# A change to a kernel

A Trainium2 kernel in Tile for eight cores. Each change is traced through the code before it is run; then its result is given, and at the end why.

## The inputs

From the reference program:

~~~python
kernel_name = 'mk_adaln_d1_jaxref_r4_1bcd97'
~~~

The reference program's inputs, by name, type and shape, before any split over the cores:

~~~text
L0_attn_x: bfloat16 [4, 1024, 256]
L0_attn_Wq_w: bfloat16 [256, 256]
L0_attn_Wq_b: bfloat16 [256]
L0_attn_Wk_w: bfloat16 [256, 256]
L0_attn_Wk_b: bfloat16 [256]
L0_attn_Wv_w: bfloat16 [256, 256]
L0_attn_Wv_b: bfloat16 [256]
L0_attn_Wo_w: bfloat16 [256, 256]
L0_attn_Wo_b: bfloat16 [256]
L0_ffn_cond: bfloat16 [4, 1024, 128]
L0_ffn_mask: bfloat16 [4, 1024]
L0_ffn_W_shared: bfloat16 [256, 256]
L0_ffn_W_expert: bfloat16 [256, 256]
L0_ffn_W_gate: bfloat16 [256, 7]
L0_ffn_bias: bfloat16 [256]
L0_c: bfloat16 [4, 256]
L0_wmod: bfloat16 [256, 1536]
~~~

## The kernel

This version passes the check below. Lines that stand in the diff are not repeated here, as marked.

~~~python
# ... lines 1 to 9 stand in the diff
        "L0_c": (("core_a", "core_b"), None),
    }
def kernel(tc, ins, outs):
    nc = tc.nc
# ... lines 14 to 30 stand in the diff
        W = {"q": ins["L0_attn_Wq_w"], "k": ins["L0_attn_Wk_w"], "v": ins["L0_attn_Wv_w"],
# ... lines 32 to 327 stand in the diff
            cc.remote_dma_broadcast_einops(every[t][:], fin[t][:], remote_sem=cc.sems[t], repeat="R p f -> S p R f")
# ... lines 329 to 355 stand in the diff
~~~

## The check

Each version is built for the chip and then run in the instruction-level simulator with its race detector on. The run must end, and the outputs must be finite and agree with the reference within bounds. A version can fail by a data race, a semaphore race, a deadlock, NaN or inf, wrong values, a read of memory that it has not written, or a refusal by the build. The simulator fills memory that was never written with NaN and refuses most reads of bytes that still belong to an earlier tile. Tile gives a tile its slot at its first write; tiles of one tag take their slots in the order in which the code first writes them, while other ready work may be reordered; a deadlock over slots is found when the kernel is built. The race detector takes semaphore waits and drains, with what follows from them, as order. Queue order serves between TensorE's matmuls and transposes, except in the row-tile case below; on another engine it does not order a compute instruction's write after an earlier compute instruction's read, whatever the distance. It also counts as data races, when nothing orders them, two engines on one PSUM bank and 32-partition quadrant, reads included; two matmuls from different row tiles of one tiling mode into one bank and quadrant; and two Pool instructions in which different Q7 cores both read or both write the same 16 partitions, the cores being counted from each operand's start partition. A wait on an engine's compute instruction covers its earlier compute instructions. Most reads of SBUF or PSUM bytes last written under another tensor's name are refused, padding included.

## Change 1, to the kernel above

~~~diff
--- before.py
+++ after.py
@@ -1,9 +1,12 @@
 from concourse import bass, mybir
+from contextlib import ExitStack
 BF = mybir.dt.bfloat16
 F32 = mybir.dt.float32
+U32 = mybir.dt.uint32
 ALU = mybir.AluOpType
 ACT = mybir.ActivationFunctionType
 AX = mybir.AxisListType
+ET = mybir.EngineType
 def input_shard_spec():
     return {
         "L0_attn_x": (("core_a", "core_b"), None, None),
@@ -14,17 +17,22 @@
     x = ins["L0_attn_x"]
     out = outs[0]
     D, T, NT, H, S = 256, 1024, 4, 16, 16
+    mm = nc.tensor.matmul
     pid = nc.partition_id()
     h = pid % 2
-    from contextlib import ExitStack
     with ExitStack() as ctx:
         cst = ctx.enter_context(tc.sbuf_pool(name="cst", bufs=1))
         wk = ctx.enter_context(tc.sbuf_pool(name="wk", bufs=2))
+        pP = ctx.enter_context(tc.sbuf_pool(name="pP", bufs=4))
         psS = ctx.enter_context(tc.psum_pool(name="psS", bufs=2))
         psO = ctx.enter_context(tc.psum_pool(name="psO", bufs=1))
         psM = ctx.enter_context(tc.psum_pool(name="psM", bufs=1))
+        def newS():
+            return psS.tile([128, 3, 512], F32, name="s", tag="s")
+        def newM():
+            return psM.tile([128, 512], F32, name="m", tag="m")
         xs = cst.tile([128, 8, D], BF, name="xs")
-        rows = cst.tile([12, 128], BF, name="rows")
+        rows = cst.tile([10, 128], BF, name="rows")
         w_nat = {n: cst.tile([128, 2, D], BF, name="n" + n) for n in ("q", "k", "v", "o", "s", "e")}
         wmod = cst.tile([128, 2, 6 * D], BF, name="wmod")
         xo = cst.tile([128, NT, D], BF, name="xo")
@@ -32,296 +40,309 @@
              "o": ins["L0_attn_Wo_w"], "s": ins["L0_ffn_W_shared"], "e": ins["L0_ffn_W_expert"]}
         xv = x[:].rearrange("o (j p) d -> p (o j) d", p=128)
         wmv = ins["L0_wmod"][:].rearrange("(c p) e -> p c e", p=128)
+        bias_src = [ins["L0_c"][:].rearrange("o (r f) -> (o r) f", r=2)] + [
+            ins[n][:].rearrange("(r f) -> r f", r=2)
+            for n in ("L0_attn_Wq_b", "L0_attn_Wv_b", "L0_attn_Wo_b", "L0_ffn_bias")]
+        CC, BQ, BV, BO, FB = 0, 2, 4, 6, 8
         def ldw(eng, n):
             eng.dma_start(out=w_nat[n][:], in_=W[n][:].rearrange("(c p) d -> p c d", p=128))
+        def ldr(eng, k):
+            eng.dma_start(out=rows[2 * k:2 * k + 2, :], in_=bias_src[k])
+        ldr(nc.scalar, 0)
         nc.sync.dma_start(out=xs[:, 0:2, :], in_=xv[:, 0:2, :])
-        nc.scalar.dma_start(out=rows[10:12, :], in_=ins["L0_c"][:].rearrange("o (r f) -> (o r) f", r=2))
         nc.scalar.dma_start(out=wmod[:, :, 0:512], in_=wmv[:, :, 0:512])
         ldw(nc.sync, "k")
         ldw(nc.sync, "q")
-        for i, n in enumerate(("L0_attn_Wq_b", "L0_attn_Wk_b", "L0_attn_Wv_b", "L0_attn_Wo_b", "L0_ffn_bias")):
-            nc.gpsimd.dma_start(out=rows[2 * i:2 * i + 2, :], in_=ins[n][:].rearrange("(r f) -> r f", r=2))
         nc.sync.dma_start(out=xs[:, 2:4, :], in_=xv[:, 2:4, :])
+        for k in range(1, 5):
+            ldr(nc.gpsimd, k)
         ldw(nc.sync, "v")
         nc.sync.dma_start(out=xs[:, 4:8, :], in_=xv[:, 4:8, :])
+        nc.sync.dma_start(out=wmod[:, :, 512:1536], in_=wmv[:, :, 512:1536])
         ldw(nc.sync, "o")
-        nc.sync.dma_start(out=wmod[:, :, 512:1536], in_=wmv[:, :, 512:1536])
         ldw(nc.sync, "s")
         ldw(nc.sync, "e")
         xov = x[:].rearrange("o (t p h) d -> p (o t) h d", p=128, h=2)
         nc.sync.dma_start(out=xo[:].rearrange("p t (h d) -> p t h d", h=1), in_=xov[:, :, bass.ds(h, 1), :])
         ident = cst.tile([128, 128], BF, name="ident")
-        nc.gpsimd.memset(ident[:], 0.0)
+        nc.vector.memset(ident[:], 0.0)
+        eoe = cst.tile([128, 3, 64], BF, name="eoe")
+        nc.vector.memset(eoe[:], 0.0)
+        hm8 = cst.tile([128, 8], BF, name="hm8")
+        nc.vector.memset(hm8[:], 1.0)
+        mfull = cst.tile([128, 65], BF, name="mfull")
+        nc.vector.memset(mfull[:], 1.0)
         nc.gpsimd.affine_select(out=ident[:], in_=ident[:], compare_op=ALU.not_equal, fill=1.0, base=0,
                                 pattern=[[-1, 128]], channel_multiplier=1)
-        swap = cst.tile([128, 128], BF, name="swap")
-        nc.gpsimd.tensor_copy(swap[:, 0:64], ident[:, 64:128])
-        nc.gpsimd.tensor_copy(swap[:, 64:128], ident[:, 0:64])
-        eoe = cst.tile([128, 3, 64], BF, name="eoe")
-        nc.gpsimd.memset(eoe[:], 0.0)
-        for k in range(3):
-            nc.gpsimd.affine_select(out=eoe[:, k, :], in_=eoe[:, k, :], compare_op=ALU.not_equal, fill=1.0,
-                                    base=-(k % 2), pattern=[[-2, 64]], channel_multiplier=1)
-        perm = cst.tile([128, 128], BF, name="perm")
-        nc.vector.tensor_copy(perm[:], eoe[:].rearrange("p a b -> p (a b)")[:, bass.ds(h * 64, 128)])
-        mfull = cst.tile([128, 65], BF, name="mfull")
-        nc.gpsimd.memset(mfull[:], 1.0)
+        nc.gpsimd.affine_select(out=eoe[:, 0:2, :], in_=eoe[:, 0:2, :], compare_op=ALU.not_equal, fill=1.0,
+                                base=0, pattern=[[-1, 2], [-2, 64]], channel_multiplier=1)
+        nc.gpsimd.affine_select(out=hm8[:], in_=hm8[:], compare_op=ALU.is_ge, fill=0.0, base=0,
+                                pattern=[[-16, 8]], channel_multiplier=1)
+        nc.gpsimd.affine_select(out=hm8[:], in_=hm8[:], compare_op=ALU.is_ge, fill=0.0, base=15,
+                                pattern=[[16, 8]], channel_multiplier=-1)
         nc.gpsimd.affine_select(out=mfull[0:64, 0:64], in_=mfull[0:64, 0:64], compare_op=ALU.is_ge, fill=0.0, base=0,
                                 pattern=[[1, 64]], channel_multiplier=-1)
         nc.gpsimd.affine_select(out=mfull[64:128, :], in_=mfull[64:128, :], compare_op=ALU.is_ge, fill=0.0, base=-1,
                                 pattern=[[1, 65]], channel_multiplier=-1)
-        mask = cst.tile([128, 2, 64], BF, name="mask")
-        for k in range(2):
-            nc.vector.tensor_copy(mask[0:64, k, :], mfull[0:64, 0:64])
-            nc.vector.tensor_copy(mask[64:128, k, :], mfull[64:128, bass.ds(h, 64)])
-        par = cst.tile([128, 2], F32, name="par")
-        pw = cst.tile([128, 4, 2, 16], F32, name="pw")
-        nc.gpsimd.memset(pw[:], 0.0)
-        nc.gpsimd.affine_select(out=pw[:], in_=pw[:], compare_op=ALU.not_equal, fill=1.0, base=0,
-                                pattern=[[-32, 4], [-16, 2], [-1, 16]], channel_multiplier=1)
-        nc.vector.tensor_reduce(out=par[:], in_=pw[:].rearrange("p r a s -> p a r s"), axis=AX.XY, op=ALU.add)
-        mhalf = cst.tile([128, 2], F32, name="mhalf")
-        nc.gpsimd.memset(mhalf[:], -0.5)
+        vaug = cst.tile([128, 8, H, S + 1], BF, name="vaug")
+        nc.gpsimd.memset(vaug[:, :, :, S:S + 1], 1.0)
+        swap = cst.tile([128, 128], BF, name="swap")
+        nc.gpsimd.tensor_copy(swap[:, 0:64], ident[:, 64:128])
+        nc.gpsimd.tensor_copy(swap[:, 64:128], ident[:, 0:64])
         ones = cst.tile([128, 128], BF, name="ones")
         nc.gpsimd.memset(ones[:], 1.0)
-        vaug = cst.tile([128, 8, H, S + 1], BF, name="vaug")
-        nc.gpsimd.memset(vaug[:], 1.0)
-        pF = [None] + [cst.tile([128, 8, t, 512], BF, name=f"pF{t}") for t in range(1, NT)]
-        pD = [cst.tile([128, H, 256], BF, name=f"pD{t}") for t in range(NT)]
+        pL = [cst.tile([128, H, 128], BF, name=f"pL{t}") for t in range(NT)]
         for t in range(NT):
-            nc.gpsimd.memset(pD[t][:, :, 192:256], 0.0)
-        mm = nc.tensor.matmul
-        ps = psM.tile([128, 512], F32, name="ps", tag="m")
-        mm(ps[:, 0:12], lhsT=rows[:], rhs=ident[0:12, 0:12], start=True, stop=True)
-        cols = cst.tile([128, 12], F32, name="cols")
-        nc.vector.tensor_copy(cols[:], ps[:, 0:12])
-        BQ, BK, BV, BO, FB, CC = 0, 2, 4, 6, 8, 10
-        sg = cst.tile([128, 2], F32, name="sg")
-        nc.scalar.activation(sg[:], cols[:, CC:CC + 2], ACT.Exp, scale=-1.0)
-        nc.vector.tensor_scalar_add(sg[:], sg[:], 1.0)
-        nc.vector.reciprocal(sg[:], sg[:])
-        sil = cst.tile([128, 2], BF, name="sil")
-        nc.vector.tensor_tensor(out=sil[:], in0=sg[:], in1=cols[:, CC:CC + 2], op=ALU.mult)
+            nc.vector.memset(pL[t][:].bitcast(U32)[:, :, 32:64], 0)
+        perm = cst.tile([128, 128], BF, name="perm")
+        nc.vector.tensor_copy(eoe[:, 2, :], eoe[:, 0, :])
+        nc.vector.tensor_copy(perm[:], eoe[:].rearrange("p a b -> p (a b)")[:, bass.ds(h * 64, 128)])
+        mask = cst.tile([128, 64], BF, name="mask")
+        hm = cst.tile([128, 8, 128], BF, name="hm")
+        hT = cst.tile([128, 2, T], BF, name="hT")
+        kT = cst.tile([128, 2, T], BF, name="kT")
+        qP = [cst.tile([128, 2, 8, 128], BF, name=f"qP{t}") for t in range(NT)]
+        wT = {n: cst.tile([128, 2, D], BF, name="t" + n) for n in ("q", "k", "v", "o", "f", "q0", "v0", "f0")}
         mod = cst.tile([128, 12], F32, name="mod")
         SA, CA, GA, SB, CB, GB = 0, 2, 4, 6, 8, 10
-        def modulate(lo, hi):
-            ps = psM.tile([128, 512], F32, name="ps", tag="m")
-            for m in range(lo, hi):
-                for kc in range(2):
-                    mm(ps[:, m:m + 1], lhsT=wmod[:, kc, m * 128:(m + 1) * 128], rhs=sil[:, kc:kc + 1],
-                       start=(kc == 0), stop=(kc == 1))
-            nc.vector.tensor_copy(mod[:, lo:hi], ps[:, lo:hi])
-        modulate(0, 4)
-        nc.vector.tensor_scalar_add(mod[:, CA:CA + 2], mod[:, CA:CA + 2], 1.0)
-        bqm = cst.tile([128, 2, 2], F32, name="bqm")
-        for a in range(2):
-            nc.vector.tensor_scalar(out=bqm[:, a, :], in0=cols[:, BQ:BQ + 2], scalar1=par[:, a:a + 1], scalar2=None,
-                                    op0=ALU.mult)
-        wT = {n: cst.tile([128, 2, D], BF, name="t" + n) for n in ("q", "k", "v", "o", "f")}
-        def wtrans(dst, src, pool=psM, tag="m"):
-            p = pool.tile([128, 512], F32, name="ps", tag=tag)
+        flat = "p a b -> p (a b)"
+        def stats(src, n):
+            st = wk.tile([128, 2, 6], F32, name="st")
+            mv = wk.tile([128, 2, 2], F32, name="mv")
+            for i in range(n):
+                nc.vector.bn_stats(out=st[:, i, :], in_=src(i))
+                nc.vector.bn_aggr(out=mv[:, i, :], in_=st[:, i, :])
+            rs = wk.tile([128, 2], F32, name="rs")
+            nc.gpsimd.tensor_scalar(out=rs[:, 0:n], in0=mv[:, 0:n, 1], scalar1=1e-5, scalar2=-0.5,
+                                    op0=ALU.add, op1=ALU.pow)
+            return mv, rs
+        xh = [None] * NT
+        def normalize(eng, t):
+            mv, rs = stats(lambda i: xs[:, 2 * t + 1 - i, :], 2)
+            xh[t] = wk.tile([128, 2, D], BF, name="xh", bufs=3)
+            for i in range(2):
+                eng.tensor_scalar(out=xh[t][:, i, :], in0=xs[:, 2 * t + 1 - i, :], scalar1=mv[:, i, 0:1],
+                                  scalar2=rs[:, i:i + 1], op0=ALU.subtract, op1=ALU.mult)
+        def wtrans(p, src):
             for dc in range(2):
                 for ec in range(2):
                     mm(p[:, dc * 256 + ec * 128: dc * 256 + ec * 128 + 128],
                        lhsT=src[:, ec, dc * 128:(dc + 1) * 128], rhs=ident[:], start=True, stop=True)
-            nc.scalar.copy(dst[:].rearrange("p a b -> p (a b)"), p[:])
-        wtrans(wT["k"], w_nat["k"])
-        wtrans(wT["q"], w_nat["q"])
-        wtrans(wT["v"], w_nat["v"])
-        hT = cst.tile([128, 2, T], BF, name="hT")
-        kT = [cst.tile([128, T], BF, name=f"kT{e}") for e in range(2)]
-        qP = [cst.tile([128, NT, 2, 2, 64], BF, name=f"qP{e}") for e in range(2)]
-        def ln_stats(src, n):
-            st = wk.tile([128, 2, 6], F32, name="st")
-            mv = wk.tile([128, 2, 2], F32, name="mv")
-            for i in range(n):
-                nc.vector.bn_stats(out=st[:, i, :], in_=src(i))
-            for i in range(n):
-                nc.vector.bn_aggr(out=mv[:, i, :], in_=st[:, i, :])
-            ve = wk.tile([128, 2], F32, name="ve")
-            nc.vector.tensor_scalar_add(ve[:, 0:n], mv[:, 0:n, 1], 1e-5)
-            rs = wk.tile([128, 2], F32, name="rs")
-            nc.gpsimd.tensor_tensor(out=rs[:, 0:n], in0=ve[:, 0:n], in1=mhalf[:, 0:n], op=ALU.pow)
-            return mv, rs
-        def stage(t):
-            mv, rs = ln_stats(lambda i: xs[:, 2 * t + i, :], 2)
-            xh = wk.tile([128, 2, D], BF, name="xh")
+        def tposeT(t, p):
             for i in range(2):
-                nc.vector.tensor_scalar(out=xh[:, i, :], in0=xs[:, 2 * t + i, :], scalar1=mv[:, i, 0:1],
-                                        scalar2=rs[:, i:i + 1], op0=ALU.subtract, op1=ALU.mult)
-            ps = psM.tile([128, 512], F32, name="ps", tag="m")
-            for i in range(2):
-                for kc in range(2):
-                    mm(ps[:, kc * 256 + i * 128: kc * 256 + i * 128 + 128],
-                       lhsT=xh[:, i, kc * 128:(kc + 1) * 128], rhs=perm[:], start=True, stop=True)
-            tk = slice(t * 256, (t + 1) * 256)
-            for kc in range(2):
-                nc.vector.tensor_scalar(out=hT[:, kc, tk], in0=ps[:, kc * 256:(kc + 1) * 256],
-                                        scalar1=mod[:, CA + kc:CA + kc + 1], scalar2=mod[:, SA + kc:SA + kc + 1],
-                                        op0=ALU.mult, op1=ALU.add)
-            ps = psM.tile([128, 512], F32, name="ps", tag="m")
+                for kc in range(2):
+                    mm(p[:, kc * 256 + i * 128: kc * 256 + i * 128 + 128],
+                       lhsT=xh[t][:, i, kc * 128:(kc + 1) * 128], rhs=perm[:], start=True, stop=True)
+        def proj_k(t, p):
             for et in range(2):
                 for kc in range(2):
-                    mm(ps[:, et * 256:(et + 1) * 256], lhsT=wT["k"][:, kc, et * 128:(et + 1) * 128],
-                       rhs=hT[:, kc, tk], start=(kc == 0), stop=(kc == 1))
-            for et in range(2):
-                nc.vector.tensor_scalar_add(kT[et][:, tk], ps[:, et * 256:(et + 1) * 256], cols[:, BK + et:BK + et + 1])
-            ps = psM.tile([128, 512], F32, name="ps", tag="m")
+                    mm(p[:, et * 256:(et + 1) * 256], lhsT=wT["k"][:, kc, et * 128:(et + 1) * 128],
+                       rhs=hT[:, kc, t * 256:(t + 1) * 256], start=(kc == 0), stop=(kc == 1))
+        def proj_q(t, p):
             hq = hT[:].rearrange("p c (j n) -> p c j n", n=128)
             for et in range(2):
-                for s in range(2):
-                    for kc in range(2):
-                        mm(ps[:, et * 128 + s * 64:et * 128 + s * 64 + 64], lhsT=wT["q"][:, kc, et * 128:(et + 1) * 128],
-                           rhs=hq[:, kc, 2 * t + 1 - s, 0:64], start=(kc == 0), stop=(kc == 1))
+                for kc in range(2):
+                    mm(p[:, et * 128:(et + 1) * 128], lhsT=wT["q"][:, kc, et * 128:(et + 1) * 128],
+                       rhs=hq[:, kc, 2 * t:2 * t + 2, 0:64], start=(kc == 0), stop=(kc == 1))
+        def proj_v(t, p):
+            for i in range(2):
+                for kc in range(2):
+                    mm(p[:, i * 256:(i + 1) * 256], lhsT=hT[:, kc, (2 * t + i) * 128:(2 * t + i + 1) * 128],
+                       rhs=wT["v"][:, kc, :], start=(kc == 0), stop=(kc == 1))
+        def evac_h(t, p, eng=None):
+            nc.vector.tensor_copy(hT[:, :, t * 256:(t + 1) * 256], p[:].rearrange("p (c n) -> p c n", c=2))
+        def evac_k(t, p):
+            nc.vector.tensor_copy(kT[:, :, t * 256:(t + 1) * 256], p[:].rearrange("p (c n) -> p c n", c=2))
+        def evac_v(t, p):
+            nc.vector.tensor_copy(vaug[:, 2 * t:2 * t + 2, :, 0:S],
+                                  p[:].rearrange("p (j h s) -> p j h s", j=2, h=H))
+        def evac_q(t, p, pool_expand):
+            qb = wk.tile([128, 2, 128], BF, name="qb")
             for et in range(2):
-                for a in range(2):
-                    nc.vector.tensor_scalar(out=qP[et][:, t, a, :, :],
-                                            in0=ps[:, et * 128:(et + 1) * 128].rearrange("p (s i) -> p s i", s=2),
-                                            scalar1=par[:, a:a + 1], scalar2=bqm[:, a, et:et + 1],
+                nc.vector.tensor_scalar_add(qb[:, et, :], p[:, et * 128:(et + 1) * 128], bqs[:, et:et + 1])
+                if not pool_expand:
+                    nc.vector.tensor_tensor(out=qP[t][:, et, :, :], in0=qb[:, et, :].unsqueeze(1).broadcast_to([128, 8, 128]),
+                                            in1=hm[:], op=ALU.mult)
+            if pool_expand:
+                for hd in range(8):
+                    nc.gpsimd.tensor_scalar(out=qP[t][:, :, hd, :], in0=qb[:], scalar1=hmf[:, hd:hd + 1], scalar2=0.0,
                                             op0=ALU.mult, op1=ALU.add)
-            ps = psM.tile([128, 512], F32, name="ps", tag="m")
-            for i in range(2):
-                for kc in range(2):
-                    mm(ps[:, i * 256:(i + 1) * 256], lhsT=hT[:, kc, (2 * t + i) * 128:(2 * t + i + 1) * 128],
-                       rhs=wT["v"][:, kc, :], start=(kc == 0), stop=(kc == 1))
-            nc.vector.tensor_copy(vaug[:, 2 * t:2 * t + 2, :, 0:S],
-                                  ps[:].rearrange("p (j h s) -> p j h s", j=2, h=H))
+        banks = []
+        for t in range(NT):
+            banks += [(t, "E", 2 * t + 1, g) for g in range(4)]
+            banks += [(t, "L", 2 * t, g) for g in range(2)]
+            banks += [(t, "F", c, g) for c in range(2 * t) for g in range(4)]
+        units = [banks[k:k + 3] for k in range(0, len(banks), 3)]
+        NU = len(units)
+        last_of = {b[0]: b for b in banks}
+        first_of = {}
+        for b in banks:
+            first_of.setdefault(b[0], b)
         def qk(u):
-            t, kind, items = u
-            st = psS.tile([128, 3, 512], F32, name="s", tag="s")
-            for n, (p, b) in enumerate(items):
-                et, r = p // 4, p % 4
-                R = slice(32 * r, 32 * r + 32)
-                qv = qP[et][R, t, :, :, :].rearrange("p a s i -> p a (s i)")
-                for i in range(2):
-                    j = 2 * b + i
-                    lw = kT[et][R, j * 128:(j + 1) * 128]
-                    if kind == "F":
-                        mm(st[:, n, i * 256:(i + 1) * 256], lhsT=lw, rhs=qv.rearrange("p a n -> p (a n)"), start=True, stop=True,
-                           tile_position=(32 * r, 0))
-                    else:
-                        sd = st[:, n, 0:384].rearrange("p (a c) -> p a c", a=2)
-                        if i == 0:
-                            mm(sd[:, :, 0:128], lhsT=lw, rhs=qv, start=True, stop=True, tile_position=(32 * r, 0))
-                        else:
-                            mm(sd[:, :, 128:192], lhsT=lw, rhs=qv[:, :, 0:64], start=True, stop=True,
-                               tile_position=(32 * r, 0))
+            st = newS()
+            for n, (t, kind, c, g) in enumerate(u):
+                if kind == "L":
+                    et, rhs = g, qP[t][:, g, :, 0:64]
+                else:
+                    et, rhs = g // 2, qP[t][:, g // 2, (g % 2) * 4:(g % 2) * 4 + 4, :]
+                mm(st[:, n, :], lhsT=kT[:, et, c * 128:(c + 1) * 128], rhs=rhs, start=True, stop=True)
             return st
         def expo(u, st):
-            t, kind, items = u
-            n = len(items)
-            p0, b0 = items[0]
-            if kind == "F":
-                f0 = b0 * 8 + p0
-                dst = pF[t][:].rearrange("p a b f -> p (a b) f")[:, f0:f0 + n, :]
-                nc.scalar.activation(dst, st[:, 0:n, :], ACT.Exp, scale=1.0 / 16.0)
-            else:
-                hs = slice(2 * p0, 2 * p0 + 2 * n)
-                dst = pD[t][:, hs, 0:192].rearrange("p (n a) c -> p n a c", a=2)
-                nc.scalar.activation(dst, st[:, 0:n, 0:384].rearrange("p n (a c) -> p n a c", a=2), ACT.Exp,
-                                     scale=1.0 / 16.0)
-                mv = pD[t][:, hs, 64:192]
-                nc.vector.tensor_tensor(out=mv, in0=mv,
-                                        in1=mask[:].rearrange("p a b -> p (a b)").unsqueeze(1).broadcast_to([128, 2 * n, 128]),
-                                        op=ALU.mult)
-        def pv(u, ot, first, last):
-            t, kind, items = u
-            for (p, b) in items:
-                for i in range(2):
-                    j = 2 * b + i
-                    for a in range(2):
-                        hd = 2 * p + a
-                        if kind == "F":
-                            base = pF[t][:].rearrange("p a b f -> p (a b) f")[:, b * 8 + p, :]
-                            lw = base[:, i * 256 + a * 128:i * 256 + a * 128 + 128]
-                        else:
-                            lw = pD[t][:, hd, i * 128:(i + 1) * 128]
-                        mm(ot[:, hd * 17:(hd + 1) * 17], lhsT=lw, rhs=vaug[:, j, hd, :],
-                           start=(first and (p, i, a) == (items[0][0], 0, 0)),
-                           stop=(last and (p, b, i, a) == (*items[-1], 1, 1)),
-                           skip_group_check=True)
-        def units(t):
-            us = []
-            for g in ((0, 1, 2), (3, 4, 5), (6, 7)):
-                us.append((t, "D", [(p, t) for p in g]))
-            fl = [(p, b) for b in range(t) for p in range(8)]
-            k = 0
-            while k < len(fl):
-                rem = len(fl) - k
-                n = 2 if rem in (2, 4) else min(3, rem)
-                us.append((t, "F", fl[k:k + n]))
-                k += n
-            return us
-        def prep_tail():
+            pt = pP.tile([128, 3, 4, 128], BF, name="p")
+            n = 0
+            while n < 3:
+                m = n
+                while m < 3 and (u[m][1] == "L") == (u[n][1] == "L") and (u[n][1] != "L" or u[m][0] == u[n][0]):
+                    m += 1
+                if u[n][1] == "L":
+                    g0, g1 = u[n][3], u[m - 1][3] + 1
+                    nc.scalar.activation(pL[u[n][0]][:, 8 * g0:8 * g1, 0:64],
+                                         st[:, n:m, :].rearrange("p n (h c) -> p (n h) c", c=64), ACT.Exp, scale=1.0 / 16.0)
+                else:
+                    nc.scalar.activation(pt[:, n:m, :, :].rearrange("p n h c -> p n (h c)"), st[:, n:m, :], ACT.Exp,
+                                         scale=1.0 / 16.0)
+                n = m
+            return pt
+        def masks(u, pt):
+            ne = [n for n in range(3) if u[n][1] == "E"]
+            if ne:
+                v = pt[:, ne[0]:ne[-1] + 1, :, 64:128].rearrange("p n h c -> p (n h) c")
+                nc.vector.tensor_tensor(out=v, in0=v, in1=mask[:].unsqueeze(1).broadcast_to([128, 4 * len(ne), 64]), op=ALU.mult)
+            nl = [n for n in range(3) if u[n][1] == "L"]
+            if nl:
+                t, g0, g1 = u[nl[0]][0], u[nl[0]][3], u[nl[-1]][3] + 1
+                v = pL[t][:, 8 * g0:8 * g1, 0:64]
+                nc.vector.tensor_tensor(out=v, in0=v, in1=mask[:].unsqueeze(1).broadcast_to([128, 8 * (g1 - g0), 64]), op=ALU.mult)
+        ots = {}
+        def pv(u, pt):
+            done = []
+            for n, b in enumerate(u):
+                t, kind, c, g = b
+                if t not in ots:
+                    ots[t] = psO.tile([128, 512], F32, name="o", tag="o")
+                heads = range(8 * g, 8 * g + 8) if kind == "L" else range(4 * g, 4 * g + 4)
+                for a, hd in enumerate(heads):
+                    lw = pL[t][:, hd, :] if kind == "L" else pt[:, n, a, :]
+                    mm(ots[t][:, hd * 17:(hd + 1) * 17], lhsT=lw, rhs=vaug[:, c, hd, :],
+                       start=(b == first_of[t] and a == 0), stop=(b == last_of[t] and hd == heads[-1]),
+                       skip_group_check=True)
+                if b == last_of[t]:
+                    done.append(t)
+            return done
+        fbb = cst.tile([128, D], F32, name="fbb")
+        xb = cst.tile([128, NT, D], F32, name="xb")
+        rowb = cst.tile([128, D], F32, name="rowb")
+        fin = [cst.tile([128, D], BF, name=f"fin{t}") for t in range(NT)]
+        every = [cst.tile([128, 8, D], BF, name=f"every{t}") for t in range(NT)]
+        def modulate(lo, hi):
+            p = newM()
+            for m in range(lo, hi):
+                for kc in range(2):
+                    mm(p[:, m:m + 1], lhsT=wmod[:, kc, m * 128:(m + 1) * 128], rhs=sil[:, kc:kc + 1],
+                       start=(kc == 0), stop=(kc == 1))
+            nc.vector.tensor_scalar(out=mod[:, lo:hi], in0=p[:, lo:hi], scalar1=0.5, scalar2=None, op0=ALU.mult)
+        wog = cst.tile([128, 2, D], BF, name="wog")
+        wfg = cst.tile([128, 2, D], BF, name="wfg")
+        wse = cst.tile([128, 2, D], F32, name="wse")
+        bb = cst.tile([128, 4], F32, name="bb")
+        rep = cst.tile([128, 4, 128], BF, name="rep")
+        dg = cst.tile([128, 4, 128], BF, name="dg")
+        def P1():
             modulate(4, 12)
-            nc.vector.tensor_scalar_add(mod[:, CB:CB + 2], mod[:, CB:CB + 2], 1.0)
-            for g in (GA, GB):
-                sgn = wk.tile([128, 2], F32, name="sgn")
-                nc.vector.tensor_scalar(out=sgn[:], in0=mod[:, g:g + 2], scalar1=0.0, scalar2=2.0, op0=ALU.is_ge, op1=ALU.mult)
-                nc.vector.tensor_scalar_add(sgn[:], sgn[:], -1.0)
-                nc.vector.tensor_tensor(out=mod[:, g:g + 2], in0=mod[:, g:g + 2], in1=sgn[:], op=ALU.mult)
-                nc.vector.scalar_tensor_tensor(out=mod[:, g:g + 2], in0=mod[:, g:g + 2], scalar=0.25, in1=sgn[:],
-                                               op0=ALU.max, op1=ALU.mult)
-            wog = wk.tile([128, 2, D], BF, name="wog")
+            nc.gpsimd.tensor_tensor(out=wse[:], in0=w_nat["s"][:], in1=w_nat["e"][:], op=ALU.add)
+            sgn = wk.tile([128, 2, 2], F32, name="sgn")
+            gv = mod[:, GA:12].rearrange("p (a b) -> p a b", b=2)[:, 0::3, :]
+            e = nc.vector
+            e.tensor_scalar(out=sgn[:], in0=gv, scalar1=0.0, scalar2=2.0, op0=ALU.is_ge, op1=ALU.mult)
+            e.tensor_scalar(out=sgn[:], in0=sgn[:], scalar1=-1.0, scalar2=None, op0=ALU.add)
+            e.tensor_tensor(out=gv, in0=gv, in1=sgn[:], op=ALU.mult)
+            e.scalar_tensor_tensor(out=gv, in0=gv, scalar=0.25, in1=sgn[:], op0=ALU.max, op1=ALU.mult)
+            e.tensor_scalar(out=mod[:, CB:CB + 2], in0=mod[:, CB:CB + 2], scalar1=1.0, scalar2=None, op0=ALU.add)
             for ec in range(2):
                 nc.gpsimd.tensor_scalar(out=wog[:, ec, :], in0=w_nat["o"][:, ec, :], scalar1=mod[:, GA + ec:GA + ec + 1],
                                         scalar2=0.0, op0=ALU.mult, op1=ALU.add)
-            wtrans(wT["o"], wog)
-            wse = wk.tile([128, 2, D], F32, name="wse")
-            nc.gpsimd.tensor_tensor(out=wse[:], in0=w_nat["s"][:], in1=w_nat["e"][:], op=ALU.add)
-            wfg = wk.tile([128, 2, D], BF, name="wfg")
             for ec in range(2):
                 nc.gpsimd.tensor_scalar(out=wfg[:, ec, :], in0=wse[:, ec, :], scalar1=mod[:, GB + ec:GB + ec + 1],
                                         scalar2=0.0, op0=ALU.mult, op1=ALU.add)
-            wtrans(wT["f"], wfg)
-            bb = cst.tile([128, 4], F32, name="bb")
-            nc.vector.tensor_tensor(out=bb[:, 0:2], in0=mod[:, GA:GA + 2], in1=cols[:, BO:BO + 2], op=ALU.mult)
-            nc.vector.tensor_tensor(out=bb[:, 2:4], in0=mod[:, GB:GB + 2], in1=cols[:, FB:FB + 2], op=ALU.mult)
-            dg = wk.tile([128, 4, 128], BF, name="dg")
+            e.tensor_tensor(out=bb[:, 0:2], in0=mod[:, GA:GA + 2], in1=cols[:, BO:BO + 2], op=ALU.mult)
+            e.tensor_tensor(out=bb[:, 2:4], in0=mod[:, GB:GB + 2], in1=cols[:, FB:FB + 2], op=ALU.mult)
             for k in range(4):
                 nc.gpsimd.tensor_scalar(out=dg[:, k, :], in0=ident[:], scalar1=bb[:, k:k + 1], scalar2=0.0,
                                         op0=ALU.mult, op1=ALU.add)
-            ps = psM.tile([128, 512], F32, name="ps", tag="m")
-            mm(ps[:], lhsT=ones[:], rhs=dg[:].rearrange("p a b -> p (a b)"), start=True, stop=True)
-            fbb = cst.tile([128, D], F32, name="fbb")
-            xb = cst.tile([128, NT, D], F32, name="xb")
-            nc.vector.tensor_copy(fbb[:], ps[:, 256:512])
-            nc.vector.tensor_tensor(out=xb[:], in0=xo[:], in1=ps[:, 0:256].unsqueeze(1).broadcast_to([128, NT, D]), op=ALU.add)
-            return fbb, xb
+            for k in range(4):
+                src = bvs[:, k:k + 1] if k < 2 else mod[:, SB + k - 2:SB + k - 1]
+                nc.gpsimd.tensor_scalar(out=rep[:, k, :], in0=ones[:], scalar1=src, scalar2=0.0, op0=ALU.mult, op1=ALU.add)
+        def P2():
+            p = newM()
+            wtrans(p, wog)
+            nc.vector.tensor_copy(wT["o"][:].rearrange(flat), p[:])
+        def P3():
+            p = newM()
+            wtrans(p, wfg)
+            nc.vector.tensor_copy(wT["f0"][:].rearrange(flat), p[:])
+            for kc in range(2):
+                nc.gpsimd.tensor_scalar(out=wT["f"][:, kc, :], in0=wT["f0"][:, kc, :], scalar1=mod[:, CB + kc:CB + kc + 1],
+                                        scalar2=0.0, op0=ALU.mult, op1=ALU.add)
+        def P4():
+            p = newM()
+            for k, w in ((0, "o"), (1, "f0")):
+                o = p[:, k * 256:(k + 1) * 256]
+                mm(o, lhsT=ones[:], rhs=dg[:, 2 * k:2 * k + 2, :].rearrange(flat), start=True, stop=False)
+                for kc in range(2):
+                    mm(o, lhsT=rep[:, 2 * k + kc, :], rhs=wT[w][:, kc, :], start=False, stop=(kc == 1))
+            nc.vector.tensor_copy(rowb[:], p[:, 0:256])
+            nc.vector.tensor_copy(fbb[:], p[:, 256:512])
+            for t in range(NT):
+                nc.gpsimd.tensor_tensor(out=xb[:, t, :], in0=xo[:, t, :], in1=rowb[:], op=ALU.add)
+        tl = {}
+        def tail0(t):
+            ot = ots[t]
+            ov = ot[:, 0:272].rearrange("p (h s) -> p h s", s=17)
+            ri = wk.tile([128, H], F32, name="ri")
+            nc.vector.reciprocal(ri[:], ov[:, :, 16])
+            on = wk.tile([128, D], BF, name="on", bufs=3)
+            nc.vector.tensor_tensor(out=on[:].rearrange("p (h s) -> p h s", s=16), in0=ov[:, :, 0:16],
+                                    in1=ri[:].unsqueeze(2).broadcast_to([128, H, 16]), op=ALU.mult)
+            tl[t] = on
         def transpose2(src, idm):
-            p = psM.tile([128, 512], F32, name="ps", tag="m")
+            p = newM()
             for c in range(2):
                 mm(p[:, c * 128:(c + 1) * 128], lhsT=src[:, c * 128:(c + 1) * 128], rhs=idm[:], start=True, stop=True)
             return p
-        def tail(t, ot, fbb, xb, cc, fin, every):
-            ov = ot[:, 0:272].rearrange("p (h s) -> p h s", s=17)
-            ri = wk.tile([128, H], F32, name="ri")
-            nc.vector.reciprocal(ri[:], ov[:, :, 16])
-            on = wk.tile([128, D], BF, name="on")
-            nc.vector.tensor_tensor(out=on[:].rearrange("p (h s) -> p h s", s=16), in0=ov[:, :, 0:16],
-                                    in1=ri[:].unsqueeze(2).broadcast_to([128, H, 16]), op=ALU.mult)
-            p = transpose2(on, swap)
+        def copy(t, o, i):
+            (nc.scalar.copy if t == NT - 1 else nc.vector.tensor_copy)(o, i)
+        def tail1(t):
+            p = transpose2(tl[t], swap)
             oT = wk.tile([128, 2, 128], BF, name="oT")
-            for c in range(2):
-                nc.vector.tensor_scalar_add(oT[:, c, :], p[:, c * 128:(c + 1) * 128], cols[:, BV + c:BV + c + 1])
-            p = psM.tile([128, 512], F32, name="ps", tag="m")
+            copy(t, oT[:].rearrange(flat), p[:, 0:256])
+            tl[t] = oT
+        def tail2(t):
+            oT = tl[t]
+            p = newM()
             for c in range(2):
                 mm(p[:, 0:256], lhsT=oT[:, c, :], rhs=wT["o"][:, c, :], start=(c == 0), stop=(c == 1))
             x1 = wk.tile([128, D], F32, name="x1")
             nc.vector.tensor_tensor(out=x1[:], in0=p[:, 0:256], in1=xb[:, t, :], op=ALU.add)
+            mv, rs = stats(lambda i: x1[:], 1)
             x1b = wk.tile([128, D], F32, name="x1b")
+            h2 = wk.tile([128, D], BF, name="h2")
+            if t < NT - 1:
+                nc.gpsimd.tensor_scalar(out=h2[:], in0=x1[:], scalar1=mv[:, 0, 0:1], scalar2=rs[:, 0:1],
+                                        op0=ALU.subtract, op1=ALU.mult)
+            else:
+                nc.vector.tensor_scalar(out=h2[:], in0=x1[:], scalar1=mv[:, 0, 0:1], scalar2=rs[:, 0:1],
+                                        op0=ALU.subtract, op1=ALU.mult)
             nc.gpsimd.tensor_tensor(out=x1b[:], in0=x1[:], in1=fbb[:], op=ALU.add)
-            mv, rs = ln_stats(lambda i: x1[:], 1)
-            h2 = wk.tile([128, D], BF, name="h2")
-            nc.vector.tensor_scalar(out=h2[:], in0=x1[:], scalar1=mv[:, 0, 0:1], scalar2=rs[:, 0:1],
-                                    op0=ALU.subtract, op1=ALU.mult)
+            tl[t] = (h2, x1b)
+        def tail3(t):
+            h2, x1b = tl[t]
             p = transpose2(h2, ident)
             hT2 = wk.tile([128, 2, 128], BF, name="hT2")
-            for c in range(2):
-                nc.vector.tensor_scalar(out=hT2[:, c, :], in0=p[:, c * 128:(c + 1) * 128],
-                                        scalar1=mod[:, CB + c:CB + c + 1], scalar2=mod[:, SB + c:SB + c + 1],
-                                        op0=ALU.mult, op1=ALU.add)
-            p = psM.tile([128, 512], F32, name="ps", tag="m")
+            copy(t, hT2[:].rearrange(flat), p[:, 0:256])
+            tl[t] = (hT2, x1b)
+        def tail4(t):
+            hT2, x1b = tl[t]
+            p = newM()
             for c in range(2):
                 mm(p[:, 0:256], lhsT=hT2[:, c, :], rhs=wT["f"][:, c, :], start=(c == 0), stop=(c == 1))
             nc.vector.tensor_tensor(out=fin[t][:], in0=p[:, 0:256], in1=x1b[:], op=ALU.add)
@@ -329,27 +350,103 @@
             cc.wait_inc(cc.sems[t], 16, acquire=[every[t][:]])
             nc.sync.dma_start(out=out[:].rearrange("b (t p h) e -> t p b (h e)", p=128, h=2)[t],
                               in_=every[t][:].rearrange("p (b h) e -> p b (h e)", h=2))
-        stage(0)
-        stage(1)
-        stage(2)
-        stage(3)
-        fbb, xb = prep_tail()
-        fin = [cst.tile([128, D], BF, name=f"fin{t}") for t in range(NT)]
-        every = [cst.tile([128, 8, D], BF, name=f"every{t}") for t in range(NT)]
-        with tc.collective(replica_groups=[list(range(8))], shared_outs=[e[:] for e in every], sems=NT) as cc:
-            allu = [u for t in range(NT) for u in units(t)]
-            ots = {}
-            sts = {}
-            for k, u in enumerate(allu):
-                if k == 0:
-                    sts[0] = qk(allu[0])
-                if k + 1 < len(allu):
-                    sts[k + 1] = qk(allu[k + 1])
-                expo(u, sts[k])
-                t = u[0]
-                first, last = t not in ots, k + 1 == len(allu) or allu[k + 1][0] != t
-                if first:
-                    ots[t] = psO.tile([128, 512], F32, name="o", tag="o")
-                pv(u, ots[t], first, last)
-                if last:
-                    tail(t, ots[t], fbb, xb, cc, fin, every)
+        with tc.collective(replica_groups=[list(range(8))], shared_outs=[e[:] for e in every], sems=NT) as cc, \
+                tc.manual_schedule(engines={ET.PE, ET.Activation, ET.DVE}):
+            cols = cst.tile([128, 10], F32, name="cols")
+            pc = newM()
+            mm(pc[:, 0:2], lhsT=rows[0:2, :], rhs=ident[0:2, 0:2], start=True, stop=True)
+            th = cst.tile([128, 2], F32, name="th")
+            nc.scalar.activation(th[:], pc[:, 0:2], ACT.Tanh, scale=0.5)
+            sil = cst.tile([128, 2], BF, name="sil")
+            normalize(nc.vector, 0)
+            nc.vector.scalar_tensor_tensor(out=sil[:], in0=th[:], scalar=1.0, in1=pc[:, 0:2], op0=ALU.add, op1=ALU.mult)
+            nc.scalar.copy(hm[:], hm8[:].unsqueeze(2).broadcast_to([128, 8, 128]))
+            hmf = cst.tile([128, 8], F32, name="hmf")
+            nc.scalar.copy(hmf[:], hm8[:])
+            modulate(0, 4)
+            nc.vector.tensor_scalar_add(mod[:, CA:CA + 2], mod[:, CA:CA + 2], 1.0)
+            sab = cst.tile([128, 2], BF, name="sab")
+            nc.vector.tensor_copy(sab[:], mod[:, SA:SA + 2])
+            s1 = newS()
+            s2 = newS()
+            wtrans(s1[:, 0, :], w_nat["k"])
+            tposeT(0, s2[:, 0, :])
+            wtrans(s1[:, 1, :], w_nat["q"])
+            def wevac(n, b, scaled=True, eng=None):
+                for kc in range(2):
+                    src = s1[:, b, kc * 256:(kc + 1) * 256]
+                    nc.scalar.activation(wT[n][:, kc, :], src, ACT.Copy, scale=mod[:, CA + kc:CA + kc + 1])
+            evac_h(0, s2[:, 0, :])
+            wevac("k", 0)
+            nc.scalar.copy(wT["q0"][:].rearrange(flat), s1[:, 1, :])
+            wevac("q", 1)
+            proj_k(0, s2[:, 1, :])
+            evac_k(0, s2[:, 1, :])
+            pb = newM()
+            mm(pb[:, 0:10], lhsT=rows[:], rhs=ident[0:10, 0:10], start=True, stop=True)
+            nc.vector.tensor_copy(cols[:], pb[:, 0:10])
+            bqs = cst.tile([128, 2], F32, name="bqs")
+            bvs = cst.tile([128, 2], F32, name="bvs")
+            def sbias(w, dst, off):
+                p = newM()
+                for et in range(2):
+                    for kc in range(2):
+                        mm(p[:, et:et + 1], lhsT=wT[w][:, kc, et * 128:(et + 1) * 128], rhs=sab[:, kc:kc + 1],
+                           start=(kc == 0), stop=(kc == 1))
+                nc.vector.tensor_tensor(out=dst[:], in0=p[:, 0:2], in1=cols[:, off:off + 2], op=ALU.add)
+            sbias("q0", bqs, BQ)
+            proj_q(0, s2[:, 2, :])
+            evac_q(0, s2[:, 2, :], False)
+            wtrans(s1[:, 2, :], w_nat["v"])
+            wevac("v", 2)
+            nc.scalar.copy(wT["v0"][:].rearrange(flat), s1[:, 2, :])
+            nc.vector.tensor_copy(mask[0:64, :], mfull[0:64, 0:64])
+            nc.vector.tensor_copy(mask[64:128, :], mfull[64:128, bass.ds(h, 64)])
+            sts = {0: qk(units[0])}
+            pts = {}
+            po = psO.tile([128, 512], F32, name="o", tag="o")
+            proj_v(0, po)
+            evac_v(0, po)
+            normalize(nc.gpsimd, 1)
+            def stage_steps(t, pe):
+                def a():
+                    p = newM(); tposeT(t, p); evac_h(t, p)
+                def b():
+                    p = newM(); proj_k(t, p); evac_k(t, p)
+                def c():
+                    p = newM(); proj_q(t, p); evac_q(t, p, pe)
+                def d():
+                    p = newM(); proj_v(t, p); evac_v(t, p)
+                return [a, b, c, d]
+            def tail_steps(t):
+                return [lambda f=f: f(t) for f in (tail1, tail2, tail3, tail4)]
+            s1_, s2_, s3_ = (stage_steps(t, t > 1) for t in (1, 2, 3))
+            t0_, t1_, t2_ = (tail_steps(t) for t in (0, 1, 2))
+            sched = {
+                0: [s1_[0], s1_[1], s1_[2]],
+                1: [s1_[3], lambda: normalize(nc.gpsimd, 2), lambda: sbias("v0", bvs, BV)],
+                2: [s2_[0], P1], 3: [s2_[1]], 4: [s2_[2], lambda: normalize(nc.gpsimd, 3)], 5: [s2_[3]],
+                6: [P2], 7: [P3], 8: [s3_[0], P4], 9: [s3_[1]], 10: [s3_[2], t0_[0]], 11: [s3_[3], t0_[1]],
+                12: [t0_[2]], 13: [t0_[3], t1_[0]], 14: [t1_[1]], 15: [t1_[2]], 16: [t1_[3]],
+                17: [t2_[0]], 18: [t2_[1]], 19: [t2_[2]], 20: [t2_[3]],
+            }
+            for k in range(NU):
+                if k + 1 < NU:
+                    if k != 1:
+                        sts[k + 1] = qk(units[k + 1])
+                pts[k] = expo(units[k], sts[k])
+                fl = sched.get(k, [])
+                for f in fl[:1]:
+                    f()
+                if k >= 1:
+                    for t in pv(units[k - 1], pts[k - 1]):
+                        tail0(t)
+                for f in fl[1:]:
+                    f()
+                if k == 1:
+                    sts[k + 1] = qk(units[k + 1])
+                masks(units[k], pts[k])
+            for t in pv(units[NU - 1], pts[NU - 1]):
+                tail0(t)
+            for f in tail_steps(NT - 1):
+                f()
~~~

### Trace

1. Hunks in order.
   - Imports, plus `U32` and `ET`.
   - Pools: `pP` (4 bufs), `newS` (3 banks), `newM` (1 bank); `rows` shrinks to 10 partitions.
   - Loads: `bias_src` replaces the bias loop and drops the K bias; some DMA order changes.
   - Constants: DVE memsets feed Pool selects; `hm8`, `eoe`, `vaug` ones column, `pL` upper halves.
   - Projections: affine parts folded into weights; `qP` becomes head-masked, eight heads per 128 rows; chunks are swapped by `2 * t + 1 - i`.
   - Attention: 3-bank units of kinds E, L and F; `pt` from `pP`.
   - Tail: split into `tail0` to `tail4`; P1 to P4 spread.
   - Driver: everything inside the collective, under `tc.manual_schedule(engines={ET.PE, ET.Activation, ET.DVE})`, with a step table.

2. PSUM space. psS is 2 x 3 banks, psO 1, psM 1: 8 banks, exactly all. SBUF: the large items are `pL` 16 KiB, `qP` 16, `every` 16, `pP` 12, `wT` 8, weights 12, and the rest smaller; about 130 KiB against 208.

3. Is the algebra still right without the K bias and shift? `kT = (Wk*CA)·xh`; the omitted term adds q·const to every key of one query, which softmax cancels. Q gets `bqs = Wq·SA + bq` from unscaled `q0`. V's offset `bvs` passes through weights that sum to one, and P4 adds `rep`·`wT["o"]` into `rowb`. The second layer does likewise with `f0` and SB, while `wT["f"]` carries CB after its `+1`. SiLU: `(tanh(c/2)+1)*c` is twice silu, and `modulate` multiplies by 0.5. Values agree.

4. Does the chunk swap keep causality? With `xs[:, 2 * t + 1 - i, :]`, chunk 2t holds source tile 2t+1 and chunk 2t+1 holds tile 2t. Query columns 0:64 are the later tile, 64:128 the earlier. E uses c=2t+1 (earlier keys): columns 0:64 unmasked, 64:128 masked by `masks`. L uses c=2t, columns 0:64 masked; `pL` 64:128 is zero through the U32 view's 32:64. F covers chunks 0 to 2t-1. `vaug` follows the same order, and `swap` restores the rows. Consistent.

5. Selects. `eoe[:, 0:2, :]` has p - a - 2b: even and odd picks, with `eoe[:, 2, :]` copied on DVE before `perm`. `hm8` keeps 16a <= p <= 16a+15, one head of 16 rows. `gv` takes columns 4,5 and 10,11 by `[0::3]`, the two gates. `rows` order is CC 0, BQ 2, BV 4, BO 6, FB 8, matching `bias_src`.

6. Units: 6, 14, 22 and 30 banks make 72, so 24 units. Cumulative 6, 20, 42, 72. Unit 0 is E,E,E; unit 1 is E,L,L; unit 6 is banks 18,19 (t=1, F) and 20 (t=2, E); unit 8 is L,L,F; unit 23 is F,F,F. `expo` splits each at the kind change, and every part of `pt` that `pv` reads is written. Unit 8's L parts merge as `(n h)` with stride 64x8=512, one bank; legal.

7. Unit 6 straddles two `o` tiles while psO has one slot. Does `pv(units[6])` deadlock? At k=7 it finishes `ots[1]`, then writes `ots[2]`; `tail0(1)` is coded only afterwards. PE must wait for the release of `ots[1]`, which depends on `tail0(1)` on DVE. DVE before that holds P3's copy, whose matmuls precede `pv` on PE, and `masks(units[7])` comes later. `tail0(1)` needs only matmuls already issued. There is no cycle if the fixed order is per engine, as the `engines` set suggests. A single order across engines would jam here; the printed lines do not show that.

8. Other slots. psS: `s1`, `s2`, then `qk(units[0])` and `qk(units[1])` take the slots that are freed after the `v0` copy and after `evac_q`, both coded earlier. Each later `qk(k+1)` needs `expo(k-1)`, already coded. For k=1 the `qk` is moved after `pv(units[0])`, with no new dependency. psM: every `newM` is read to the end within its own step; `pc` is last read by the `sil` op before `modulate(0, 4)`. `po` is drained by `evac_v` before `ots[0]`.

9. Are producers coded before readers? `qk(units[2])` at k=1 needs `qP[1]`, from step 2 of k=0: yes. Unit 6's t=2 bank: `qk` at k=5, `qP[2]` at k=4, `vaug` at k=5, `pv` at k=7. Unit 14: `qk` at k=13, `qP[3]` at k=10, `vaug` at 11. `bvs` at k=1 precedes P1's `rep` at k=2. P4 at 8 precedes `tail2(0)` at 12. `on` with 3 bufs holds t=0 (k=2 to 10), t=1 (7 to 13), t=2 (14 to 17).

10. Cross-engine cycles through Pool. `normalize` waits DVE stats, Pool `pow`, then xh; `mv` with two bufs needs the use two calls earlier, already coded. `xh[3]` reuses `xh[0]`, read by `tposeT(0)` before the loop. No reverse wait appears.

11. Accumulation. In `pv`, only the first matmul of a tile has start; it clears the bank's bits, and other heads' first writes then overwrite, as the Trainium skill states for disjoint columns. P4's second start clears bits after the first group is finished; data remain. All these outputs cover 128 partitions. The former row tiles with `tile_position` are gone, so that collision cannot arise.

12. Legality. `scalar_tensor_tensor` reads one PSUM input (`pc`). Pool never takes PSUM: `rs`, `h2`, `xb` and `x1b` come from SBUF. `ACT.Copy` with a [128,1] `scale` is an ordinary pointer operand on ScalarE; Tanh sits with Exp in one table set by the Trainium skill. Matmul outputs in 2-D with 3-D `rhs` have equal counts, 512 or 128; any builder shape check is unseen.

13. The tail's remote broadcast is unchanged except that it is spread: send, `wait_inc`, store per t, the same order on all cores. Its engine is unseen; sends of t precede waits of t on every core.

14. Weighing: no certain fault is found. The riskiest access is the first write of `ots[2]` in unit 6; it closes by `tail0(t)` on DVE depending only on earlier PE work. A pass is expected, with a residual chance of a slot deadlock or build refusal.

Verdict before the run: it passes the check (chance of passing: 75 in 100).

### Result

The version was refused by the build.

~~~text
AssertionError: tensor_scalar on nc.gpsimd: op0=add and op1=pow must each be one of bypass, add, subtract, mult, max, min, is_equal, is_gt, is_ge, is_le, is_lt, the Pool engine's TENSOR_SCALAR op set (neuron-cc: NCC_IXCG966 "Instruction engine check failed (Pool)"; a bit-vector op pair is a Vector-engine-only form there, NCC_IBIR766). not_equal and the bit-vector ops run on nc.vector.tensor_scalar; divide, pow, mod and abs_max on neither engine's tensor_scalar
~~~

## Trying a fix

The message refuses a Pool tensor_scalar whose op pair is add and pow. Only `stats` has it: `scalar1=1e-5, scalar2=-0.5` with `op0=ALU.add, op1=ALU.pow`. Change 1 made this line by fusing the old `ve` addition with the Pool `tensor_tensor` power over `mhalf`, and removed `mhalf`. The message also bars pow from the Vector engine's tensor_scalar, so moving the fused line would not help. A repair needs the sum mv + 1e-5 in an admitted pair, then a power with a tensor exponent, the form that the passing kernel used on Pool. Both stay on Pool, so DVE's fixed order is unchanged. `mhalf` returns as a [128, 2] constant, enough for n of 1 or 2. The other printed Pool `tensor_scalar` calls use mult/add or subtract/mult, all in the list; no other printed line uses pow.

~~~diff
--- before.py
+++ after.py
@@ -92,4 +92,6 @@
         ones = cst.tile([128, 128], BF, name="ones")
         nc.gpsimd.memset(ones[:], 1.0)
+        mhalf = cst.tile([128, 2], F32, name="mhalf")
+        nc.gpsimd.memset(mhalf[:], -0.5)
         pL = [cst.tile([128, H, 128], BF, name=f"pL{t}") for t in range(NT)]
         for t in range(NT):
@@ -114,6 +116,8 @@
                 nc.vector.bn_aggr(out=mv[:, i, :], in_=st[:, i, :])
             rs = wk.tile([128, 2], F32, name="rs")
-            nc.gpsimd.tensor_scalar(out=rs[:, 0:n], in0=mv[:, 0:n, 1], scalar1=1e-5, scalar2=-0.5,
-                                    op0=ALU.add, op1=ALU.pow)
+            ve = wk.tile([128, 2], F32, name="ve")
+            nc.gpsimd.tensor_scalar(out=ve[:, 0:n], in0=mv[:, 0:n, 1], scalar1=1e-5, scalar2=0.0,
+                                    op0=ALU.add, op1=ALU.add)
+            nc.gpsimd.tensor_tensor(out=rs[:, 0:n], in0=ve[:, 0:n], in1=mhalf[:, 0:n], op=ALU.pow)
             return mv, rs
         xh = [None] * NT
~~~

Add/add is in the printed op set, and the Pool `tensor_tensor` power is the form that passed before, so this refusal should go. `mhalf` and two `ve` buffers add 24 data bytes per partition before padding. `ve` is written and read on Pool from partition 0, so its Q7 cores keep their partitions, and its slots free without DVE. The build stopped early, so a slot deadlock or another refusal may still show; that is the main risk. Chance of passing: 73 in 100.

The patched version passed the check.

The run confirms that the build accepts the add and the tensor-exponent power on Pool and that nothing behind the refusal fails the check; nothing was run on a chip. The patch cures the fault. It gives up only the fusion, one Pool instruction becoming two, and keeps the rest of the change. The unchanged `mult`/`add` and `subtract`/`mult` calls passed too, so the code shows no other place to mend.

## Why change 1 failed

The rule is the build's: each ALU op of a Pool `tensor_scalar` must be in that instruction's own op set, whatever another instruction form admits. The deciding call is reached first through `normalize(nc.vector, 0)`, early inside the collective, while the kernel is being traced. Before the change these lines were protected because the exponent was a tensor operand of `tensor_tensor`, not an immediate.

On a chip. The build refuses this version, so no program exists and nothing reaches a chip.

The trace in hindsight. Step 12 went wrong. It checked Pool operands only for memory: "Pool never takes PSUM: `rs`, `h2`, `xb` and `x1b` come from SBUF". It never asked whether the power is legal in Pool's `tensor_scalar`, so step 14's "no certain fault is found" fell with it. Step 10 likewise passed over "Pool `pow`" as mere ordering.

The diff itself gave the cue: it removes a `tensor_tensor` with `op=ALU.pow` and a whole constant kept only to hold the exponent, and puts the exponent in `scalar2`. The moves of `xh` and `h2` to Pool also bring a new pair there, `subtract` with `mult`, which the build accepts. The op set could be read from the build message, not from the kernel.

Step 4 reaches the right result but leaves out `perm`, which puts the core's own even or odd rows into the first 64 columns of each chunk, the ones that `proj_q` reads.

Two details are false without touching the outcome. Step 9 puts `tail2(0)` at k=12; `t0_[1]` is `tail2` and stands at k=11, still after P4 at k=8. Step 6 says that `expo` splits each unit at the kind change; it splits between L and the other kinds, so unit 6 (F, F, E) is one activation. The patched version keeps the lines behind both, and its run showed no second fault.

To carry over. When a change fuses an elementwise pair into one Pool `tensor_scalar`, or moves a `tensor_scalar` to Pool, check each ALU op against that instruction's own op set; `pow` accepted in Pool's `tensor_tensor` is refused there.
